# A change to a kernel

A Trainium2 kernel in Tile for eight cores. Each change is traced through the code before it is run; then its result is given, and at the end why.

## The inputs

From the reference program:

~~~python
kernel_name = 'mk_flamingo_gated_d1_seqx_r4_635fb9'
~~~

The reference program's inputs, by name, type and shape, before any split over the cores:

~~~text
x: bfloat16 [32, 128, 512]
ctx_512: bfloat16 [32, 128, 128]
g_xattn: bfloat16 [1]
g_ffn: bfloat16 [1]
L0_xattn_Wq: bfloat16 [2048, 512]
L0_xattn_w_kc_q: bfloat16 [16, 128, 384]
L0_xattn_w_kc_kv: bfloat16 [16, 128, 128]
L0_xattn_W_qr: bfloat16 [16, 384, 64]
L0_xattn_W_kr: bfloat16 [16, 128, 64]
L0_xattn_Wo: bfloat16 [512, 2048]
L0_ffn_router: bfloat16 [512, 8]
L0_ffn_w_up_gate: bfloat16 [8, 512, 704]
L0_ffn_w_down: bfloat16 [8, 352, 512]
L0_ffn_shared_w_up_gate: bfloat16 [512, 2816]
L0_ffn_shared_w_down: bfloat16 [1408, 512]
~~~

## The kernel

This version passes the check below.

~~~python
import numpy as np
import ml_dtypes
import concourse.bass as bass
from concourse import mybir
from concourse.kernels.custom_comms.mesh import tile_mesh_allgather_device
from concourse.libnrt import PhysicalAddress, get_dma_mask_from_physical, logical_to_physical_core_id
F32 = mybir.dt.float32
F16 = mybir.dt.float16
BF16 = mybir.dt.bfloat16
I32 = mybir.dt.int32
U32 = mybir.dt.uint32
ACT = mybir.ActivationFunctionType
ALU = mybir.AluOpType
AX = mybir.AxisListType
GROUPS = [list(range(8))]
NSTAT = 8
NOVF = 7
NBLK = NSTAT + NOVF
CAP = 1280.0
EPS = 1e-5
def input_shard_spec():
    all8 = ("core_a", "core_b", "hbm")
    return {
        "x": (all8, None, None),
        "ctx_512": (all8, None, None),
        "L0_xattn_Wq": (all8, None),
        "L0_xattn_w_kc_q": (all8, None, None),
        "L0_xattn_W_qr": (all8, None, None),
        "L0_xattn_w_kc_kv": (all8, None, None),
        "L0_xattn_Wo": (None, all8),
    }
def _tables():
    inv = 1.0 / 10000.0 ** (np.arange(0, 128, 2, dtype=np.float32) / 128)
    fr = np.arange(128, dtype=np.float32)[:, None] * inv[None]
    sin = np.repeat(np.sin(fr), 2, -1).astype(np.float32)
    cos = np.repeat(np.cos(fr), 2, -1).astype(np.float32)
    sinr = np.concatenate([-sin[:, :64], sin[:, 64:]], -1)
    ident = np.eye(128, dtype=np.float32)
    upper = (np.arange(128)[:, None] < np.arange(128)[None]).astype(np.float32)
    iota8 = np.tile(np.arange(8, dtype=np.float32)[None], (128, 1))
    iota16 = np.tile(np.arange(16, dtype=np.float32)[None], (128, 1))
    stat = np.tile(128.0 * np.arange(8, dtype=np.float32)[None], (128, 1))
    f32 = np.concatenate([cos, sinr, iota8, iota16, stat, 896.0 - stat], 1).astype(np.float32)
    ones = np.ones((128, 128), np.float32)
    f16 = np.concatenate([ident, upper, ones], 1).astype(np.float16)
    mask = np.zeros((8, 16, 8, 8), np.float32)
    for r in range(8):
        mask[r, :, :r, :] = 1.0
    return f32, f16, ident.astype(ml_dtypes.bfloat16), mask.reshape(8, -1)
def _root_route(arm):
    rank = arm.logical % 8
    root = logical_to_physical_core_id(arm.logical - rank, arm.node_id_4, trn_type="TRN2")
    pa = PhysicalAddress.from_phys(root, node_id=arm.node_id_4)
    legal = get_dma_mask_from_physical(arm.pa.phys, root)
    picked = [e for e in range(16) if legal >> e & 1][:8]
    assert len(picked) == 8
    return rank, {"pid": pa.pnc, "routing_id": pa.rid, "dma_engine_mask": sum(1 << e for e in picked)}
def kernel(tc, ins, outs):
    nc = tc.nc
    out = outs[0]
    f32np, f16np, idbf_np, mask_np = _tables()
    c32_d = nc.inline_tensor(f32np, name="c32tab")
    c16_d = nc.inline_tensor(f16np, name="c16tab")
    idb_d = nc.inline_tensor(idbf_np, name="idbtab")
    msk_d = nc.inline_tensor(mask_np, name="msktab")
    def act_copy(o, i):
        return nc.scalar.activation(o, i, ACT.Copy)
    def dve_copy(o, i):
        return nc.vector.tensor_copy(o, i)
    def after(later, earlier):
        tc.add_manual_dep(later.ins, earlier.ins.name, mybir.DependencyInfo(mybir.DependencyClass.Sync, mybir.DependencyReason.DATA), reason="bulk load behind the exchanges")
    with (
        tc.tile_pool(name="per", bufs=1) as per,
        tc.tile_pool(name="wst", bufs=5) as wst,
        tc.tile_pool(name="dr", bufs=1, space=bass.MemoryType.DRAM) as dr,
        tc.psum_pool(name="ps", bufs=1) as psp,
    ):
        nbuf = {"sc": 4, "cx": 2, "tp": 1, "po": 1}
        def ps(shape, dt=F32, tag="sc"):
            return psp.tile(shape, dt, name=f"ps_{tag}", tag=tag, bufs=nbuf[tag])
        pre_cm = tc.tile_pool(name="att", bufs=1)
        att = pre_cm.__enter__()
        at2_cm = tc.tile_pool(name="at2", bufs=2)
        at2 = at2_cm.__enter__()
        pre_cm2 = tc.tile_pool(name="pre", bufs=1)
        pre = pre_cm2.__enter__()
        wkq = pre.tile([128, 2, 384], BF16, name="wkq")
        nc.sync.dma_start(out=wkq[:], in_=ins["L0_xattn_w_kc_q"].rearrange("h k q -> k h q"))
        idb = per.tile([128, 128], BF16, name="idb")
        nc.scalar.dma_start(out=idb[:], in_=idb_d[:, :])
        wqr = pre.tile([128, 2, 3, 64], BF16, name="wqr")
        nc.sync.dma_start(out=wqr[:], in_=ins["L0_xattn_W_qr"].rearrange("h (j q) r -> q h j r", q=128))
        wq = pre.tile([128, 2, 512], BF16, name="wq")
        nc.scalar.dma_start(out=wq[:], in_=ins["L0_xattn_Wq"].rearrange("(h k) d -> k h d", k=128))
        c32 = per.tile([128, 296], F32, name="c32")
        nc.scalar.dma_start(out=c32[:], in_=c32_d[:, :])
        cx = pre.tile([128, 4, 128], BF16, name="cx")
        nc.sync.dma_start(out=cx[:], in_=ins["ctx_512"].rearrange("t p d -> p t d"))
        c16 = per.tile([128, 384], F16, name="c16")
        nc.scalar.dma_start(out=c16[:], in_=c16_d[:, :])
        id16 = c16[:, 0:128]
        upper = c16[:, 128:256]
        ones = c16[:, 256:384]
        cosT = c32[:, 0:128]
        sinT = c32[:, 128:256]
        iota8 = c32[:, 256:264]
        iota16 = c32[:, 264:280]
        stat8 = c32[:, 280:288]
        ovf8 = c32[:, 288:296]
        xb = per.tile([128, 4, 512], BF16, name="xb")
        for t in range(0, 4, 2):
            nc.sync.dma_start(out=xb[:, t:t + 2], in_=ins["x"][t:t + 2].rearrange("t p d -> p t d"))
        wkr = pre.tile([128, 16, 64], BF16, name="wkr")
        nc.scalar.dma_start(out=wkr[:], in_=ins["L0_xattn_W_kr"].rearrange("h d r -> d h r"))
        gsc = per.tile([128, 2], BF16, name="gsc")
        nc.scalar.dma_start(out=gsc[:, 0:1], in_=ins["g_xattn"][:].partition_broadcast(128))
        nc.scalar.dma_start(out=gsc[:, 1:2], in_=ins["g_ffn"][:].partition_broadcast(128))
        wo = pre.tile([128, 4, 256], BF16, name="wo")
        wkv = pre.tile([128, 2, 128], BF16, name="wkv")
        rtr = per.tile([128, 4, 8], BF16, name="rtr")
        msk = per.tile([16, 64], F32, name="msk")
        pid = nc.sync.partition_id()
        mh = per.tile([128, 4], F32, name="mh")
        nc.gpsimd.memset(mh[:], -0.5)
        zt = per.tile([128, 512], F16, name="zt")
        nc.gpsimd.memset(zt[:], 0.0)
        one8 = per.tile([128, 8], F32, name="one8")
        nc.gpsimd.memset(one8[:], 1.0)
        xg = dr.tile([NBLK * 128, 512], F16, name="xg")
        og = dr.tile([NBLK * 128, 512], F16, name="og")
        x1 = per.tile([128, 4, 512], F32, name="x1")
        xn2 = per.tile([128, 4, 512], F16, name="xn2")
        xn2T = per.tile([128, 4, 512], F16, name="xn2T")
        wsu = per.tile([128, 4, 2816], BF16, name="wsu")
        wsd = per.tile([128, 11, 512], BF16, name="wsd")
        th = per.tile([128, 2], F32, name="th")
        def ln_stats(src, st, t):
            nc.vector.bn_stats(st[:, t, 0:6], src)
            nc.vector.bn_aggr(st[:, t, 6:8], st[:, t, 0:6])
        def rstd_of(st, t0, t1):
            nc.vector.tensor_scalar_add(st[:, t0:t1, 8:9], st[:, t0:t1, 7:8], EPS)
            nc.gpsimd.tensor_tensor(st[:, t0:t1, 9:10], st[:, t0:t1, 8:9], mh[:, t0:t1].unsqueeze(2), ALU.pow)
        order_cm = tc.manual_schedule(engines={mybir.EngineType.PE, mybir.EngineType.Activation, mybir.EngineType.DVE, mybir.EngineType.Pool})
        order_cm.__enter__()
        warm = per.tile([128, 8], F32, name="warm")
        nc.scalar.activation(warm[:], one8[:], ACT.Exp)
        kvr = att.tile([128, 4, 128], F16, name="kvr")
        ta = pre.tile([128, 4, 128], F32, name="ta")
        tb = pre.tile([128, 4, 128], F32, name="tb")
        nc.gpsimd.tensor_tensor(ta[:], cx[:], cosT.unsqueeze(1).to_broadcast([128, 4, 128]), ALU.mult)
        wkT = pre.tile([128, 6, 128], BF16, name="wkT")
        pt = ps([128, 6, 128], BF16)
        for h in range(2):
            for j in range(3):
                nc.tensor.transpose(pt[:, h * 3 + j, :], wkq[:, h, j * 128:(j + 1) * 128], idb[:])
        dve_copy(wkT[:], pt[:])
        pp = ps([128, 2, 64])
        for h in range(2):
            for j in range(3):
                nc.tensor.matmul(pp[:, h, :], wkT[:, h * 3 + j, :], wqr[:, h, j, :], start=(j == 0), stop=(j == 2))
        ph = pre.tile([128, 2, 64], F16, name="ph")
        dve_copy(ph[:], pp[:])
        pw = ps([128, 4, 2, 64])
        for c in range(4):
            for h in range(2):
                nc.tensor.matmul(pw[:, c, h, :], wq[:, h, c * 128:(c + 1) * 128], ph[:, h, :], start=True, stop=True)
        wf_m = pre.tile([128, 512], F16, name="wf_m")
        act_copy(wf_m[:], pw[:].rearrange("p c h r -> p (c h r)"))
        wf = pre.tile([128, 8, 512], F16, name="wf")
        tile_mesh_allgather_device(tc, wf[:], wf_m[:], "R p f -> S p R f", replica_groups=GROUPS)
        st1 = pre.tile([128, 4, 10], F32, name="st1")
        xn = pre.tile([128, 4, 512], F16, name="xn")
        xnT = pre.tile([128, 4, 512], F16, name="xnT")
        nc.vector.tensor_tensor(tb[:, :, 0:64], cx[:, :, 64:128], sinT[:, 0:64].unsqueeze(1).to_broadcast([128, 4, 64]), ALU.mult)
        nc.vector.tensor_tensor(tb[:, :, 64:128], cx[:, :, 0:64], sinT[:, 64:128].unsqueeze(1).to_broadcast([128, 4, 64]), ALU.mult)
        ln_stats(xb[:, 0, :], st1, 0)
        nc.vector.tensor_tensor(kvr[:], ta[:], tb[:], ALU.add)
        ln_stats(xb[:, 1, :], st1, 1)
        rstd_of(st1, 0, 2)
        kvT = pre.tile([128, 512], F16, name="kvT")
        pt = ps([128, 512], F16, "tp")
        for b in range(4):
            nc.tensor.transpose(pt[:, b * 128:(b + 1) * 128], kvr[:, b, :], id16)
        gate = dve_copy(kvT[:], pt[:])
        after(nc.sync.dma_start(out=wo[:], in_=ins["L0_xattn_Wo"].rearrange("(c p) k -> p c k", p=128)), gate)
        after(nc.sync.dma_start(out=wkv[:], in_=ins["L0_xattn_w_kc_kv"].rearrange("h k d -> k h d")), gate)
        krT = att.tile([128, 8, 512], F16, name="krT")
        qrT = att.tile([128, 8, 512], F16, name="qrT")
        ln_stats(xb[:, 2, :], st1, 2)
        ln_stats(xb[:, 3, :], st1, 3)
        rstd_of(st1, 2, 4)
        nc.scalar.activation(th[:], gsc[:], ACT.Tanh)
        for p in range(8):
            pk = ps([128, 512], F32, "cx" if p % 3 == 2 else "sc")
            nc.tensor.matmul(pk[:], wkr[:, 2 * p:2 * p + 2, :].rearrange("d h r -> d (h r)"), kvT[:], start=True, stop=True)
            act_copy(krT[:, p, :], pk[:])
        for t in range(4):
            nc.vector.tensor_scalar(xn[:, t, :], xb[:, t, :], st1[:, t, 6:7], st1[:, t, 9:10], ALU.subtract, ALU.mult)
        for cc in range(2):
            pt = ps([128, 2, 512], F16)
            for c2 in range(2):
                c = cc * 2 + c2
                for t in range(4):
                    nc.tensor.transpose(pt[:, c2, t * 128:(t + 1) * 128], xn[:, t, c * 128:(c + 1) * 128], id16)
            (dve_copy if cc == 0 else act_copy)(xnT[:, cc * 2:cc * 2 + 2, :], pt[:])
        woT = pre.tile([128, 2, 512], BF16, name="woT")
        pt = ps([128, 2, 512], BF16)
        for h in range(2):
            for c in range(4):
                nc.tensor.transpose(pt[:, h, c * 128:(c + 1) * 128], wo[:, c, h * 128:(h + 1) * 128], idb[:])
        act_copy(woT[:], pt[:])
        g_m = pre.tile([128, 1024], F16, name="g_m")
        gw = att.tile([128, 8, 1024], F16, name="gw")
        def fold_out():
            for h in range(2):
                pg = ps([128, 512])
                nc.tensor.matmul(pg[:], wkv[:, h, :], woT[:, h, :], start=True, stop=True)
                nc.scalar.activation(g_m[:, h * 512:(h + 1) * 512], pg[:], ACT.Copy, scale=th[:, 0:1])
            tile_mesh_allgather_device(tc, gw[:], g_m[:], "R p f -> S p R f", replica_groups=GROUPS, stream="g")
        def q_rope(p, copy):
            pq = ps([128, 512], F32, "cx")
            for c in range(4):
                nc.tensor.matmul(pq[:], wf[:, p, c * 128:(c + 1) * 128], xnT[:, c, :], start=(c == 0), stop=(c == 3))
            return copy(qrT[:, p, :], pq[:])
        st2 = per.tile([128, 4, 10], F32, name="st2")
        G = [dict() for _ in range(8)]
        B = [dict() for _ in range(4)]
        def scores(i):
            b, q4 = divmod(i, 2)
            sl = slice(b * 128, (b + 1) * 128)
            g = G[i]
            g["ex"] = at2.tile([128, 8, 128], F16, name="ex", bufs=3)
            for n in ("nmx", "sm", "rc"):
                g[n] = at2.tile([128, 8], F32, name=n, bufs=3)
            g["sc"] = [ps([128, 4, 128]), ps([128, 4, 128])]
            for p4 in range(4):
                p = q4 * 4 + p4
                for h2 in range(2):
                    nc.tensor.matmul(g["sc"][h2][:, p4, :], qrT[64 * h2:64 * h2 + 64, p, sl], krT[64 * h2:64 * h2 + 64, p, sl], start=True, stop=True)
        def maxes(i):
            g = G[i]
            for h2 in range(2):
                nc.vector.tensor_reduce(g["nmx"][:, h2 * 4:h2 * 4 + 4], g["sc"][h2][:], AX.X, ALU.max, negate=True)
        def exps(i, h2):
            g = G[i]
            for p4 in range(4):
                s = h2 * 4 + p4
                nc.scalar.activation(g["ex"][:, s, :], g["sc"][h2][:, p4, :], ACT.Exp, bias=g["nmx"][:, s:s + 1], accum_out=g["sm"][:, s:s + 1])
        def normalise(i, h2):
            g = G[i]
            if h2 == 0:
                g["an"] = at2.tile([128, 8, 128], F16, name="an")
            s4 = slice(h2 * 4, h2 * 4 + 4)
            nc.vector.reciprocal(g["rc"][:, s4], g["sm"][:, s4])
            nc.gpsimd.tensor_tensor(g["an"][:, s4, :], g["ex"][:, s4, :], g["rc"][:, s4].unsqueeze(2).to_broadcast([128, 4, 128]), ALU.mult)
        def transposes(i):
            g = G[i]
            pt = ps([128, 8, 128], F16, "tp")
            for s in range(8):
                nc.tensor.transpose(pt[:, s, :], g["an"][:, s, :], id16)
            g["aT"] = at2.tile([128, 8, 128], F16, name="aT")
            dve_copy(g["aT"][:], pt[:])
        def context(i):
            b, q4 = divmod(i, 2)
            g = G[i]
            if q4 == 0:
                B[b]["ct"] = at2.tile([128, 8, 2, 128], F16, name="ct")
            g["pc"] = []
            for hf in range(2):
                pc = ps([128, 4, 128], F32, "cx")
                nc.tensor.matmul(pc[:].rearrange("p a s -> p (a s)"), kvr[:, b, :], g["aT"][:, hf * 4:hf * 4 + 4, :].rearrange("p a s -> p (a s)"), start=True, stop=True)
                g["pc"].append(pc)
        def context_out(i):
            b, q4 = divmod(i, 2)
            for hf in range(2):
                (act_copy if hf or q4 else dve_copy)(B[b]["ct"][:, q4 * 4:q4 * 4 + 4, hf, :], G[i]["pc"][hf][:])
        def outproj(i, n0, n1):
            b, q4 = divmod(i, 2)
            if q4 == 0 and n0 == 0:
                B[b]["po"] = ps([128, 512], F32, "po")
            for n in range(n0, n1):
                p, hf = q4 * 4 + n % 4, n // 4
                nc.tensor.matmul(B[b]["po"][:], B[b]["ct"][:, p, hf, :], gw[:, p, hf * 512:hf * 512 + 512], start=(q4 == 0 and n == 0), stop=(q4 == 1 and n == 7))
        def residual(b):
            nc.vector.tensor_tensor(x1[:, b, :], B[b]["po"][:], xb[:, b, :], ALU.add)
        def ln2(b):
            ln_stats(x1[:, b, :], st2, b)
            rstd_of(st2, b, b + 1)
        def ln_apply(b):
            nc.vector.tensor_scalar(xn2[:, b, :], x1[:, b, :], st2[:, b, 6:7], st2[:, b, 9:10], ALU.subtract, ALU.mult)
        def ln_transpose(b):
            B[b]["lt"] = ps([128, 4, 128], F16, "tp" if b == 3 else "cx")
            for c in range(4):
                nc.tensor.transpose(B[b]["lt"][:, c, :], xn2[:, b, c * 128:(c + 1) * 128], id16)
        def ln_transpose_out(b):
            dve_copy(xn2T[:, :, b * 128:(b + 1) * 128], B[b]["lt"][:])
        mx = per.tile([128, 4, 8], F32, name="mx")
        mi = per.tile([128, 4, 8], U32, name="mi")
        oh = per.tile([128, 4, 2, 8], F32, name="oh")
        oc = per.tile([128, 9, 8], F16, name="oc")
        nc.gpsimd.memset(oc[:, 0, :], 0.0)
        def logits(t):
            pl = ps([128, 8], F32, "tp")
            for c in range(4):
                nc.tensor.matmul(pl[:], xn2T[:, c, t * 128:(t + 1) * 128], rtr[:, c, :], start=(c == 0), stop=(c == 3))
            nc.vector.max(mx[:, t, :], pl[:])
            nc.vector.max_index(mi[:, t, :], mx[:, t, :], pl[:])
            nc.vector.tensor_tensor(oh[:, t], iota8.unsqueeze(1).to_broadcast([128, 2, 8]), mi[:, t, 0:2].unsqueeze(2).to_broadcast([128, 2, 8]), ALU.is_equal)
            nc.vector.tensor_tensor(oc[:, 5 + t, :], oh[:, t, 0], oh[:, t, 1], ALU.add)
            nc.vector.tensor_tensor(oc[:, t + 1, :], oc[:, t, :], oc[:, 5 + t, :], ALU.add)
        S = [dict() for _ in range(11)]
        def shared_mm(j, s0, s1):
            for kind in (0, 1):
                if s0 == 0:
                    S[j][kind] = ps([128, 512], F32, "cx" if j == 2 else "sc")
                z = S[j][kind]
                o = 1408 * kind + j * 128
                for c in range(4):
                    nc.tensor.matmul(z[:, s0:s1], wsu[:, c, o:o + 128], xn2T[:, c, s0:s1], start=(c == 0), stop=(c == 3))
        W = [None] * NBLK
        late = {}
        def load_block_weights(b, e, eng):
            pool = late["pool"] if b % 8 >= 5 else wst
            wb = pool.tile([128, 4 * 704 + 3 * 512], BF16, name="wb")
            W[b] = wb
            return [
                eng.dma_start(out=wb[:, 0:2816].rearrange("p (c m) -> p c m", c=4), in_=ins["L0_ffn_w_up_gate"][e, :, :].rearrange("o (c p) m -> p (o c) m", p=128)),
                eng.dma_start(out=wb[:, 2816:3840].rearrange("p (c m) -> p c m", c=2), in_=ins["L0_ffn_w_down"][e, 0:256, :].rearrange("o (c p) m -> p (o c) m", p=128)),
                eng.dma_start(out=wb[0:96, 3840:4352], in_=ins["L0_ffn_w_down"][e, 256:352, :].rearrange("o p m -> (o p) m")),
            ]
        for p in range(4):
            gate = q_rope(p, dve_copy)
            if p == 0:
                fold_out()
        bulk = [
            nc.sync.dma_start(out=wsu[:], in_=ins["L0_ffn_shared_w_up_gate"].rearrange("(c p) m -> p c m", p=128)),
            nc.sync.dma_start(out=xg[:, :].rearrange("(b p) f -> p b f", p=128), in_=zt[:].unsqueeze(1).to_broadcast([128, NBLK, 512])),
            nc.sync.dma_start(out=rtr[:], in_=ins["L0_ffn_router"].rearrange("(c p) e -> p c e", p=128)),
            nc.sync.dma_start(out=msk[:], in_=msk_d[bass.ds(pid, 1), :].rearrange("o (p f) -> (o p) f", p=16)),
        ]
        for b in range(5):
            bulk += load_block_weights(b, slice(b, b + 1), nc.sync)
        bulk.append(nc.sync.dma_start(out=wsd[:], in_=ins["L0_ffn_shared_w_down"].rearrange("(j p) n -> p j n", p=128)))
        for load in bulk:
            after(load, gate)
        scores(0)
        maxes(0)
        for p in range(4, 8):
            q_rope(p, dve_copy if p > 4 else act_copy)
        for g in range(9):
            even = g % 2 == 0
            if g >= 4 and even:
                residual((g - 4) // 2)
            if g >= 1:
                transposes(g - 1)
            if g + 1 < 8:
                scores(g + 1)
            if g < 8:
                exps(g, 0)
                normalise(g, 0)
            if g >= 2:
                outproj(g - 2, 0, 3)
            if g >= 1:
                context(g - 1)
            if g + 1 < 8:
                maxes(g + 1)
            if g >= 6 and even:
                ln_transpose_out((g - 6) // 2)
            if g < 8:
                exps(g, 1)
                normalise(g, 1)
            if g >= 1:
                context_out(g - 1)
            if g >= 6 and even:
                logits((g - 6) // 2)
            if g == 8:
                shared_mm(0, 0, 256)
            if g >= 5 and not even:
                ln_apply((g - 5) // 2)
            if g >= 2:
                outproj(g - 2, 3, 8)
            if g >= 5 and not even:
                ln_transpose((g - 5) // 2)
            if g >= 4 and even:
                ln2((g - 4) // 2)
        ln_apply(2)
        outproj(7, 0, 8)
        residual(3)
        ln_transpose(2)
        ln_transpose_out(2)
        ln2(3)
        shared_mm(1, 0, 256)
        for j in range(2):
            shared_mm(j, 256, 384)
        logits(2)
        ln_apply(3)
        shared_mm(2, 0, 384)
        ln_transpose(3)
        ln_transpose_out(3)
        shared_mm(0, 384, 512)
        logits(3)
        for j in range(1, 3):
            shared_mm(j, 384, 512)
        pre_cm2.__exit__(None, None, None)
        order_cm.__exit__(None, None, None)
        at2_cm.__exit__(None, None, None)
        pre_cm.__exit__(None, None, None)
        with tc.tile_pool(name="moe", bufs=1) as moe, tc.tile_pool(name="blk", bufs=3) as blk, tc.tile_pool(name="wst2", bufs=3) as wst2:
            late["pool"] = wst2
            for b in range(5, 8):
                load_block_weights(b, slice(b, b + 1), nc.sync)
            hsT = moe.tile([128, 11, 512], F16, name="hsT")
            def shared_act(j, spare_dve=False):
                sg = blk.tile([128, 512], F16, name="sg")
                nc.scalar.activation(sg[:], S[j][0][:], ACT.Silu)
                if spare_dve:
                    su = blk.tile([128, 512], F16, name="su")
                    act_copy(su[:], S[j][1][:])
                    nc.gpsimd.tensor_tensor(hsT[:, j, :], su[:], sg[:], ALU.mult)
                else:
                    nc.vector.tensor_tensor(hsT[:, j, :], S[j][1][:], sg[:], ALU.mult)
            for j in range(3):
                shared_act(j, True)
            pr = ps([128, 5, 8], F32, "po")
            nc.tensor.matmul(pr[:, 4, :], ones, oc[:, 4, :], start=True, stop=True)
            nc.tensor.matmul(pr[:, 0:4, :].rearrange("p a e -> p (a e)"), ones, oc[:, 0:4, :].rearrange("p a e -> p (a e)"), start=True, stop=False)
            nc.tensor.matmul(pr[:, 0:4, :].rearrange("p a e -> p (a e)"), upper, oc[:, 5:9, :].rearrange("p a e -> p (a e)"), start=False, stop=True)
            shared_mm(3, 0, 512)
            rk = moe.tile([128, 5, 8], F32, name="rk")
            dve_copy(rk[:], pr[:])
            cnt = rk[:, 4, :]
            nb = moe.tile([128, 4, 8], F32, name="nb")
            rks = moe.tile([128, 4, 8], F32, name="rks")
            sl4 = moe.tile([128, 4, 8], F32, name="sl4")
            tmp = moe.tile([128, 4, 2, 8], F32, name="tmp")
            sli = moe.tile([128, 8], I32, name="sli")
            nc.vector.tensor_scalar(nb[:, 0, :], cnt, 128.0, None, ALU.is_gt)
            nc.vector.tensor_tensor(rks[:], rk[:, 0:4, :], stat8.unsqueeze(1).to_broadcast([128, 4, 8]), ALU.add)
            for j in range(2, 4):
                nc.vector.scalar_tensor_tensor(nb[:, 0, :], cnt, 128.0 * j, nb[:, 0, :], ALU.is_gt, ALU.add)
            nc.vector.tensor_tensor_scan(nb[:, 1, :], one8[:], nb[:, 0, :], 0.0, ALU.mult, ALU.add)
            nc.vector.tensor_tensor(nb[:, 2, :], nb[:, 1, :], nb[:, 0, :], ALU.subtract)
            nc.vector.scalar_tensor_tensor(nb[:, 3, :], nb[:, 2, :], 128.0, ovf8, ALU.mult, ALU.add)
            nc.vector.scalar_tensor_tensor(sl4[:], rk[:, 0:4, :], 127.5, nb[:, 3, :].unsqueeze(1).to_broadcast([128, 4, 8]), ALU.is_ge, ALU.mult)
            nc.vector.tensor_tensor(sl4[:], sl4[:], rks[:], ALU.add)
            nc.vector.tensor_tensor(tmp[:], oh[:], sl4[:].unsqueeze(2).to_broadcast([128, 4, 2, 8]), ALU.mult)
            with nc.allow_low_precision("whole slot numbers below 1920"):
                nc.vector.tensor_reduce(sli[:], tmp[:].rearrange("p t k e -> p (t k) e"), AX.X, ALU.add)
            scat = []
            for t in range(4):
                for k in range(2):
                    i = nc.gpsimd.indirect_dma_start(
                        out=xg[:, :], out_offset=bass.IndirectOffsetOnAxis(ap=sli[:, t * 2 + k:t * 2 + k + 1], axis=0),
                        in_=xn2[:, t, :], in_offset=None)
                    for j in scat:
                        tc.declare_no_dep(i.ins, j.ins, reason="rows of distinct slots")
                    scat.append(i)
            be = moe.tile([128, 8, 8], F32, name="be")
            nc.vector.tensor_tensor(be[:], iota16[:, 0:8].unsqueeze(2).to_broadcast([128, 8, 8]), nb[:, 1, :].unsqueeze(1).to_broadcast([128, 8, 8]), ALU.is_ge)
            bef = moe.tile([128, 8], F32, name="bef")
            nc.vector.tensor_reduce(bef[:], be[:], AX.X, ALU.add)
            bei = moe.tile([128, 8], I32, name="bei")
            nc.vector.tensor_scalar(bei[:], bef[:], 7.0, None, ALU.min)
            shared_act(3, True)
            cm = moe.tile([16, 8], F32, name="cm")
            dve_copy(cm[:], rk[0:16, 4, :])
            call = moe.tile([16, 8, 8], F32, name="call")
            tile_mesh_allgather_device(tc, call[:], cm[:], "R p f -> S p R f", replica_groups=GROUPS)
            for j in range(4, 11):
                shared_mm(j, 0, 512)
                shared_act(j)
            XB, XT, HT = {}, [None] * NBLK, [None] * NBLK
            def load_xg(q):
                n = min(2, NBLK - 2 * q)
                XB[q] = blk.tile([128, 2, 512], F16, name="xgb", bufs=4)
                nc.sync.dma_start(out=XB[q][:, 0:n, :], in_=xg[q * 256:q * 256 + n * 128, :].rearrange("(b p) f -> p b f", p=128))
            def stage_a(b):
                pt = ps([128, 4, 128], F16, "tp")
                for c in range(4):
                    nc.tensor.transpose(pt[:, c, :], XB[b // 2][:, b % 2, c * 128:(c + 1) * 128], id16)
                XT[b] = blk.tile([128, 4, 128], F16, name="xgT")
                dve_copy(XT[b][:], pt[:])
            def stage_b(b):
                wb = W[b]
                pgt = ps([128, 3, 128])
                pup = ps([128, 3, 128])
                for half, pz in ((0, pgt), (1, pup)):
                    for j in range(3):
                        for c in range(4):
                            o = c * 704 + half * 352 + j * 128
                            nc.tensor.matmul(pz[:, j, :], wb[:, o:o + 128], XT[b][:, c, :], start=(c == 0), stop=(c == 3))
                sgb = blk.tile([128, 3, 128], F16, name="sgb")
                nc.scalar.activation(sgb[:], pgt[:], ACT.Silu)
                HT[b] = blk.tile([128, 3, 128], F16, name="hT")
                nc.vector.tensor_tensor(HT[b][:], pup[:], sgb[:], ALU.mult)
            def stage_c(b):
                wb = W[b]
                pd = ps([128, 512], F32, "cx")
                for j in range(3):
                    k = 128 if j < 2 else 96
                    nc.tensor.matmul(pd[:], HT[b][0:k, j, :], wb[0:k, 2816 + j * 512:2816 + (j + 1) * 512], start=(j == 0), stop=(j == 2))
                ob = blk.tile([128, 512], F16, name="ob")
                act_copy(ob[:], pd[:])
                nc.scalar.dma_start(out=og[b * 128:(b + 1) * 128, :], in_=ob[:])
            for q in range(4):
                load_xg(q)
            stage_a(0)
            stage_a(1)
            for b in range(NBLK):
                if b % 2 == 0 and b // 2 + 4 < 8:
                    load_xg(b // 2 + 4)
                if b + 8 < NBLK:
                    j = b
                    e = nc.sync.value_load(bei[0:1, j:j + 1], min_val=0, max_val=7)
                    load_block_weights(b + 8, bass.ds(e, 1), nc.sync)
                stage_b(b)
                if b + 2 < NBLK:
                    stage_a(b + 2)
                if b >= 1:
                    stage_c(b - 1)
            stage_c(NBLK - 1)
            cmk = moe.tile([16, 8, 8], F32, name="cmk")
            nc.vector.tensor_tensor(cmk[:], call[:], msk[:].rearrange("p (r e) -> p r e", r=8), ALU.mult)
            cps = moe.tile([16, 8], F32, name="cps")
            nc.vector.tensor_reduce(cps[:], cmk[:].rearrange("p r e -> p e r"), AX.X, ALU.add)
            e0 = moe.tile([16, 128], F32, name="e0")
            nc.vector.memset(e0[:], 0.0625)
            pv = ps([128, 8], F32, "po")
            nc.tensor.matmul(pv[:], e0[:], cps[:], start=True, stop=True)
            gp = moe.tile([128, 4, 8], F32, name="gp")
            nc.vector.tensor_tensor(gp[:], rk[:, 0:4, :], pv[:].unsqueeze(1).to_broadcast([128, 4, 8]), ALU.add)
            nc.vector.tensor_scalar(gp[:], gp[:], CAP - 0.5, None, ALU.is_lt)
            nc.vector.tensor_tensor(tmp[:], oh[:], gp[:].unsqueeze(2).to_broadcast([128, 4, 2, 8]), ALU.mult)
            vld = moe.tile([128, 4, 2], F32, name="vld")
            nc.vector.tensor_reduce(vld[:].rearrange("p t k -> p (t k)"), tmp[:].rearrange("p t k e -> p (t k) e"), AX.X, ALU.add)
            dl = moe.tile([128, 4], F32, name="dl")
            nc.vector.tensor_tensor(dl[:], mx[:, :, 0], mx[:, :, 1], ALU.subtract)
            tz = moe.tile([128, 4], F32, name="tz")
            nc.scalar.activation(tz[:], dl[:], ACT.Tanh, scale=0.5)
            wt = moe.tile([128, 4, 2], F32, name="wt")
            nc.vector.tensor_scalar(wt[:, :, 0], tz[:], 0.5, 0.5, ALU.mult, ALU.add)
            nc.vector.tensor_scalar(wt[:, :, 1], tz[:], -0.5, 0.5, ALU.mult, ALU.add)
            nc.vector.tensor_tensor(wt[:], wt[:], vld[:], ALU.mult)
            nc.vector.tensor_scalar(wt[:], wt[:], th[:, 1:2], None, ALU.mult)
            ok = {}
            for t in range(4):
                for k in range(2):
                    ok[t, k] = moe.tile([128, 512], F16, name=f"ok{t}{k}")
                    nc.gpsimd.indirect_dma_start(
                        out=ok[t, k][:], out_offset=None, in_=og[:, :],
                        in_offset=bass.IndirectOffsetOnAxis(ap=sli[:, t * 2 + k:t * 2 + k + 1], axis=0))
            fin = moe.tile([128, 4, 512], BF16, name="fin")
            every = moe.tile([128, 4, 8, 512], BF16, name="every")
            with tc.collective(replica_groups=GROUPS, shared_outs=[every[:]], sems=4) as cc:
                pd = []
                for t in range(4):
                    pd.append(ps([128, 512]))
                    for j in range(11):
                        nc.tensor.matmul(pd[t][:], hsT[:, j, t * 128:(t + 1) * 128], wsd[:, j, :], start=(j == 0), stop=(j == 10))
                for t in range(4):
                    acc = x1[:, t, :]
                    steps = [(pd[t][:], th[:, 1:2]), (ok[t, 0][:], wt[:, t, 0:1]), (ok[t, 1][:], wt[:, t, 1:2])]
                    if t >= 2:
                        steps = steps[1:] + steps[:1]
                    for i, (v, w) in enumerate(steps):
                        nc.vector.scalar_tensor_tensor(acc if i < 2 else fin[:, t, :], v, w, acc, ALU.mult, ALU.add)
                    for arm in tc.SwitchCoreId([mybir.EngineType.Pool, mybir.EngineType.SP]):
                        rank, route = _root_route(arm)
                        cc.remote_dma(every[:, t, rank, :], fin[:, t, :], remote_sem=cc.sems[t], **route)
                        if rank == 0:
                            cc.wait_inc(cc.sems[t], 64, acquire=[every[:, t]])
                            nc.sync.dma_start(out=out.rearrange("(r t) p f -> p r t f", t=4)[:, :, t, :], in_=every[:, t])
~~~

## The check

Each version is built for the chip and then run in the instruction-level simulator with its race detector on. The run must end, and the outputs must be finite and agree with the reference within bounds. A version can fail by a data race, a semaphore race, a deadlock, NaN or inf, wrong values, a read of memory that it has not written, or a refusal by the build. The simulator fills memory that was never written with NaN and refuses most reads of bytes that still belong to an earlier tile. Tile gives a tile its slot at its first write; tiles of one tag take their slots in the order in which the code first writes them, while other ready work may be reordered; a deadlock over slots is found when the kernel is built. The race detector takes semaphore waits and drains, with what follows from them, as order. Queue order serves between TensorE's matmuls and transposes, except in the row-tile case below; on another engine it does not order a compute instruction's write after an earlier compute instruction's read, whatever the distance. It also counts as data races, when nothing orders them, two engines on one PSUM bank and 32-partition quadrant, reads included; two matmuls from different row tiles of one tiling mode into one bank and quadrant; and two Pool instructions in which different Q7 cores both read or both write the same 16 partitions, the cores being counted from each operand's start partition. A wait on an engine's compute instruction covers its earlier compute instructions. Most reads of SBUF or PSUM bytes last written under another tensor's name are refused, padding included.

## Change 1, to the kernel above

~~~diff
--- before.py
+++ after.py
@@ -40,7 +40,7 @@
     iota8 = np.tile(np.arange(8, dtype=np.float32)[None], (128, 1))
     iota16 = np.tile(np.arange(16, dtype=np.float32)[None], (128, 1))
     stat = np.tile(128.0 * np.arange(8, dtype=np.float32)[None], (128, 1))
-    f32 = np.concatenate([cos, sinr, iota8, iota16, stat, 896.0 - stat], 1).astype(np.float32)
+    f32 = np.concatenate([cos, sinr, iota8, iota16, stat, 896.0 - stat, 4.0 * stat], 1).astype(np.float32)
     ones = np.ones((128, 128), np.float32)
     f16 = np.concatenate([ident, upper, ones], 1).astype(np.float16)
     mask = np.zeros((8, 16, 8, 8), np.float32)
@@ -92,7 +92,7 @@
         nc.sync.dma_start(out=wqr[:], in_=ins["L0_xattn_W_qr"].rearrange("h (j q) r -> q h j r", q=128))
         wq = pre.tile([128, 2, 512], BF16, name="wq")
         nc.scalar.dma_start(out=wq[:], in_=ins["L0_xattn_Wq"].rearrange("(h k) d -> k h d", k=128))
-        c32 = per.tile([128, 296], F32, name="c32")
+        c32 = per.tile([128, 304], F32, name="c32")
         nc.scalar.dma_start(out=c32[:], in_=c32_d[:, :])
         cx = pre.tile([128, 4, 128], BF16, name="cx")
         nc.sync.dma_start(out=cx[:], in_=ins["ctx_512"].rearrange("t p d -> p t d"))
@@ -107,6 +107,7 @@
         iota16 = c32[:, 264:280]
         stat8 = c32[:, 280:288]
         ovf8 = c32[:, 288:296]
+        base8 = c32[:, 296:304]
         xb = per.tile([128, 4, 512], BF16, name="xb")
         for t in range(0, 4, 2):
             nc.sync.dma_start(out=xb[:, t:t + 2], in_=ins["x"][t:t + 2].rearrange("t p d -> p t d"))
@@ -122,11 +123,9 @@
         pid = nc.sync.partition_id()
         mh = per.tile([128, 4], F32, name="mh")
         nc.gpsimd.memset(mh[:], -0.5)
-        zt = per.tile([128, 512], F16, name="zt")
-        nc.gpsimd.memset(zt[:], 0.0)
         one8 = per.tile([128, 8], F32, name="one8")
         nc.gpsimd.memset(one8[:], 1.0)
-        xg = dr.tile([NBLK * 128, 512], F16, name="xg")
+        xg = dr.tile([32 * 128, 512], F16, name="xg")
         og = dr.tile([NBLK * 128, 512], F16, name="og")
         x1 = per.tile([128, 4, 512], F32, name="x1")
         xn2 = per.tile([128, 4, 512], F16, name="xn2")
@@ -298,16 +297,39 @@
         mi = per.tile([128, 4, 8], U32, name="mi")
         oh = per.tile([128, 4, 2, 8], F32, name="oh")
         oc = per.tile([128, 9, 8], F16, name="oc")
-        nc.gpsimd.memset(oc[:, 0, :], 0.0)
+        nc.gpsimd.tensor_scalar(oc[:, 0, :], iota8, 4.0, None, ALU.mult)
+        rk = per.tile([128, 5, 8], F32, name="rk")
+        slx = per.tile([128, 8], I32, name="slx")
+        tmpx = per.tile([128, 4, 2, 8], F32, name="tmpx")
+        scat = []
         def logits(t):
-            pl = ps([128, 8], F32, "tp")
+            pl = ps([128, 2, 8], F32, "tp")
             for c in range(4):
-                nc.tensor.matmul(pl[:], xn2T[:, c, t * 128:(t + 1) * 128], rtr[:, c, :], start=(c == 0), stop=(c == 3))
-            nc.vector.max(mx[:, t, :], pl[:])
-            nc.vector.max_index(mi[:, t, :], mx[:, t, :], pl[:])
+                nc.tensor.matmul(pl[:, 0, :], xn2T[:, c, t * 128:(t + 1) * 128], rtr[:, c, :], start=(c == 0), stop=(c == 3))
+            if t == 1:
+                ranks(0, pl[:, 1, :])
+            nc.vector.max(mx[:, t, :], pl[:, 0, :])
+            nc.vector.max_index(mi[:, t, :], mx[:, t, :], pl[:, 0, :])
+            if t == 1:
+                dispatch(0, pl[:, 1, :])
             nc.vector.tensor_tensor(oh[:, t], iota8.unsqueeze(1).to_broadcast([128, 2, 8]), mi[:, t, 0:2].unsqueeze(2).to_broadcast([128, 2, 8]), ALU.is_equal)
             nc.vector.tensor_tensor(oc[:, 5 + t, :], oh[:, t, 0], oh[:, t, 1], ALU.add)
             nc.vector.tensor_tensor(oc[:, t + 1, :], oc[:, t, :], oc[:, 5 + t, :], ALU.add)
+        def ranks(t, pr):
+            nc.tensor.matmul(pr, ones, oc[:, t, :], start=True, stop=False)
+            nc.tensor.matmul(pr, upper, oc[:, 5 + t, :], start=False, stop=True)
+        def dispatch(t, pr):
+            nc.vector.tensor_tensor(tmpx[:, t], oh[:, t], pr.unsqueeze(1).to_broadcast([128, 2, 8]), ALU.mult)
+            with nc.allow_low_precision("whole slot numbers below 4096"):
+                nc.vector.tensor_reduce(slx[:, 2 * t:2 * t + 2], tmpx[:, t], AX.X, ALU.add)
+            for k in range(2):
+                i = nc.gpsimd.indirect_dma_start(
+                    out=xg[:, :], out_offset=bass.IndirectOffsetOnAxis(ap=slx[:, t * 2 + k:t * 2 + k + 1], axis=0),
+                    in_=xn2[:, t, :], in_offset=None)
+                for j in scat:
+                    tc.declare_no_dep(i.ins, j.ins, reason="rows of distinct slots")
+                scat.append(i)
+            nc.vector.tensor_tensor(rk[:, t, :], pr, base8, ALU.subtract)
         S = [dict() for _ in range(11)]
         def shared_mm(j, s0, s1):
             for kind in (0, 1):
@@ -334,7 +356,6 @@
                 fold_out()
         bulk = [
             nc.sync.dma_start(out=wsu[:], in_=ins["L0_ffn_shared_w_up_gate"].rearrange("(c p) m -> p c m", p=128)),
-            nc.sync.dma_start(out=xg[:, :].rearrange("(b p) f -> p b f", p=128), in_=zt[:].unsqueeze(1).to_broadcast([128, NBLK, 512])),
             nc.sync.dma_start(out=rtr[:], in_=ins["L0_ffn_router"].rearrange("(c p) e -> p c e", p=128)),
             nc.sync.dma_start(out=msk[:], in_=msk_d[bass.ds(pid, 1), :].rearrange("o (p f) -> (o p) f", p=16)),
         ]
@@ -387,20 +408,28 @@
         outproj(7, 0, 8)
         residual(3)
         ln_transpose(2)
+        ln2(3)
+        pr = ps([128, 4, 8], F32, "po")
+        ranks(1, pr[:, 1, :])
         ln_transpose_out(2)
-        ln2(3)
         shared_mm(1, 0, 256)
+        dispatch(1, pr[:, 1, :])
+        ln_apply(3)
         for j in range(2):
             shared_mm(j, 256, 384)
-        logits(2)
-        ln_apply(3)
-        shared_mm(2, 0, 384)
         ln_transpose(3)
         ln_transpose_out(3)
+        logits(2)
+        shared_mm(2, 0, 384)
         shared_mm(0, 384, 512)
         logits(3)
-        for j in range(1, 3):
-            shared_mm(j, 384, 512)
+        ranks(2, pr[:, 2, :])
+        dispatch(2, pr[:, 2, :])
+        shared_mm(1, 384, 512)
+        ranks(3, pr[:, 3, :])
+        dispatch(3, pr[:, 3, :])
+        nc.tensor.matmul(pr[:, 0, :], ones, oc[:, 4, :], start=True, stop=True)
+        shared_mm(2, 384, 512)
         pre_cm2.__exit__(None, None, None)
         order_cm.__exit__(None, None, None)
         at2_cm.__exit__(None, None, None)
@@ -421,13 +450,8 @@
                     nc.vector.tensor_tensor(hsT[:, j, :], S[j][1][:], sg[:], ALU.mult)
             for j in range(3):
                 shared_act(j, True)
-            pr = ps([128, 5, 8], F32, "po")
-            nc.tensor.matmul(pr[:, 4, :], ones, oc[:, 4, :], start=True, stop=True)
-            nc.tensor.matmul(pr[:, 0:4, :].rearrange("p a e -> p (a e)"), ones, oc[:, 0:4, :].rearrange("p a e -> p (a e)"), start=True, stop=False)
-            nc.tensor.matmul(pr[:, 0:4, :].rearrange("p a e -> p (a e)"), upper, oc[:, 5:9, :].rearrange("p a e -> p (a e)"), start=False, stop=True)
+            nc.vector.tensor_tensor(rk[:, 4, :], pr[:, 0, :], base8, ALU.subtract)
             shared_mm(3, 0, 512)
-            rk = moe.tile([128, 5, 8], F32, name="rk")
-            dve_copy(rk[:], pr[:])
             cnt = rk[:, 4, :]
             nb = moe.tile([128, 4, 8], F32, name="nb")
             rks = moe.tile([128, 4, 8], F32, name="rks")
@@ -446,21 +470,21 @@
             nc.vector.tensor_tensor(tmp[:], oh[:], sl4[:].unsqueeze(2).to_broadcast([128, 4, 2, 8]), ALU.mult)
             with nc.allow_low_precision("whole slot numbers below 1920"):
                 nc.vector.tensor_reduce(sli[:], tmp[:].rearrange("p t k e -> p (t k) e"), AX.X, ALU.add)
-            scat = []
-            for t in range(4):
-                for k in range(2):
-                    i = nc.gpsimd.indirect_dma_start(
-                        out=xg[:, :], out_offset=bass.IndirectOffsetOnAxis(ap=sli[:, t * 2 + k:t * 2 + k + 1], axis=0),
-                        in_=xn2[:, t, :], in_offset=None)
-                    for j in scat:
-                        tc.declare_no_dep(i.ins, j.ins, reason="rows of distinct slots")
-                    scat.append(i)
             be = moe.tile([128, 8, 8], F32, name="be")
             nc.vector.tensor_tensor(be[:], iota16[:, 0:8].unsqueeze(2).to_broadcast([128, 8, 8]), nb[:, 1, :].unsqueeze(1).to_broadcast([128, 8, 8]), ALU.is_ge)
             bef = moe.tile([128, 8], F32, name="bef")
             nc.vector.tensor_reduce(bef[:], be[:], AX.X, ALU.add)
             bei = moe.tile([128, 8], I32, name="bei")
             nc.vector.tensor_scalar(bei[:], bef[:], 7.0, None, ALU.min)
+            nb4 = moe.tile([128, 8], F32, name="nb4")
+            nc.vector.tensor_scalar(nb4[:], nb[:, 0, :], -1.0, 4.0, ALU.mult, ALU.add)
+            bq = moe.tile([128, 8, 8], F32, name="bq")
+            nc.vector.tensor_tensor(bq[:], be[:], nb4[:].unsqueeze(1).to_broadcast([128, 8, 8]), ALU.mult)
+            qf = moe.tile([128, 8], F32, name="qf")
+            nc.vector.tensor_reduce(qf[:], bq[:], AX.X, ALU.add)
+            nc.vector.scalar_tensor_tensor(qf[:], qf[:], 1.0, iota8, ALU.add, ALU.add)
+            qi = moe.tile([128, 8], I32, name="qi")
+            nc.vector.tensor_scalar(qi[:], qf[:], 31.0, 128.0, ALU.min, ALU.mult)
             shared_act(3, True)
             cm = moe.tile([16, 8], F32, name="cm")
             dve_copy(cm[:], rk[0:16, 4, :])
@@ -470,14 +494,21 @@
                 shared_mm(j, 0, 512)
                 shared_act(j)
             XB, XT, HT = {}, [None] * NBLK, [None] * NBLK
+            xg4 = xg[:, :].rearrange("(e q p) f -> p e q f", q=4, p=128)
             def load_xg(q):
-                n = min(2, NBLK - 2 * q)
-                XB[q] = blk.tile([128, 2, 512], F16, name="xgb", bufs=4)
-                nc.sync.dma_start(out=XB[q][:, 0:n, :], in_=xg[q * 256:q * 256 + n * 128, :].rearrange("(b p) f -> p b f", p=128))
+                XB[2 * q] = XB[2 * q + 1] = blk.tile([128, 2, 512], F16, name="xgb", bufs=4)
+                if q < 4:
+                    nc.sync.dma_start(out=XB[2 * q][:], in_=xg4[:, 2 * q:2 * q + 2, 0, :])
+                else:
+                    for b in range(2 * q, min(2 * q + 2, NBLK)):
+                        load_ovf(b)
+            def load_ovf(b):
+                o = nc.sync.value_load(qi[0:1, b - 8:b - 7], min_val=0, max_val=31 * 128)
+                nc.sync.dma_start(out=XB[b][:, b % 2, :], in_=xg[bass.ds(o, 128), :])
             def stage_a(b):
                 pt = ps([128, 4, 128], F16, "tp")
                 for c in range(4):
-                    nc.tensor.transpose(pt[:, c, :], XB[b // 2][:, b % 2, c * 128:(c + 1) * 128], id16)
+                    nc.tensor.transpose(pt[:, c, :], XB[b][:, b % 2, c * 128:(c + 1) * 128], id16)
                 XT[b] = blk.tile([128, 4, 128], F16, name="xgT")
                 dve_copy(XT[b][:], pt[:])
             def stage_b(b):
~~~

### Trace

1. The diff, hunk by hunk.
 - `_tables`: the table gains `4.0 * stat`, making 304 columns.
 - `c32` grows to [128, 304], and `base8 = c32[:, 296:304]` is new.
 - `zt` and its memset go. `xg` grows from 15*128 to 32*128 rows of DRAM.
 - `oc[:, 0, :]` becomes `4*iota8` on Pool. `rk`, `slx`, `tmpx` join `per`. `logits` takes a [128, 2, 8] `tp` tile. `ranks` and `dispatch` are new, with the row scatters moved into them.
 - `bulk` loses the DMA that wrote zeros over all of `xg`.
 - The tail of the ordered region is reordered. `pr` (tag `po`) is written there, one rank group for each of token tiles 1 to 3.
 - The expert phase loses the old rank matmuls, `rk` tile and scatters. `nb4`, `bq`, `qf`, `qi` are added.
 - `load_xg` reads block 0 of each expert through `xg4`. `load_ovf` reads at a register offset. `stage_a` indexes `XB[b]`.

2. Table widths: 128 + 128 + 8 + 16 + 8 + 8 + 8 = 304, which matches the tile. `base8` is 512·e, because `stat` is 128·e. Closed.

3. Slot arithmetic. `nc.gpsimd.tensor_scalar(oc[:, 0, :], iota8, 4.0, None, ALU.mult)` puts 4e on every partition. It reads and writes SBUF only, so Pool may run it. `ones` sums 128 partitions, giving 512e, and `upper` adds the earlier rows. For tile t, `oc[:, t, :]` also carries the picks of tiles 0..t-1. The result is 512e + rank, at most 4095, exact in fp32 PSUM. F16 holds 28 plus at most 4 picks exactly. One expert can receive at most 512 tokens, which is its 4 blocks, so slots are distinct. Closed by `xg = dr.tile([32 * 128, 512], F16, name="xg")`.

4. Does the second group in the bank of `pl` damage the logits? The Trainium skill's PSUM page says a first matmul clears `has_written` bits over the bank and not its data. The logits group has already received its last matmul when `ranks(0, pl[:, 1, :])` opens, so nothing accumulates there later. Both groups precede `nc.vector.max` in program order, and Tile serialises PE against DVE by bank. `oc[:, 5, :]` was written by `logits(0)` at g = 6, two groups earlier. Closed.

5. `pr` in tag `po`, which has one slot. Its predecessor is `B[3]["po"]`, last read by `residual(3)`, which precedes `ranks(1, ...)`. `ranks(1)` needs `oc[:, 1]` and `oc[:, 6]`, written at g = 8. `ranks(2)` follows `logits(2)` and `logits(3)`; `ranks(3)` waits for the bank reads of `dispatch(2)`; the count matmul into `pr[:, 0, :]` waits for those of `dispatch(3)`. Every DVE predecessor stands earlier in written order, so no cycle forms. Each group stops before the next opens. `pv`, the next `po` tile, comes long after `rk[:, 4, :]` is formed. Closed.

6. Does the reorder of `tp`, `cx` or Pool work block? `ln_transpose(3)` takes `tp` after `logits(1)` and `dispatch(0)` release it. `logits(2)` takes it after `ln_transpose_out(3)`, then `logits(3)`. `shared_mm(2, 0, 384)` takes both `cx` slots after `ln_transpose_out(2)`, and reads columns below 384, covered by `ln_transpose_out(0)` to `ln_transpose_out(2)`. On Pool, `ln2(3)`'s pow stands before the scatters of `dispatch(1)`, so `ln_apply(3)` is not behind them. Closed.

7. `dispatch` operands: `tmpx[:, t]` multiplies SBUF `oh` by one PSUM input, which is legal on DVE. The reduction [128, 2, 8] to [128, 2] is inside `allow_low_precision`. Scatter sources `xn2[:, t, :]` are written by `ln_apply(t)` earlier. `rk[:, t, :]` subtracts `base8` and leaves the rank the old code had. `rk[:, 4, :]` is the total, from `oc[:, 4]`. Closed.

8. Overflow blocks. For overflow block j of expert E, `be` is 1 for e < E, so the sum of 4 - nb is 4E minus the overflow blocks before E. Adding 1 and j gives 4E + 1 + local index, the correct block. For j past the last overflow block, all eight entries are 1, so the value is 32 - total + 1 + j, at least 33, clamped by `31.0, ALU.min` to 31 and then 3968. Rows 3968 to 4095 are in bounds. `qi[0:1, b - 8:b - 7]` runs over columns 0 to 6 of 8. Closed for indices.

9. `XB` trips: q = 0 writes both halves of one tile; q = 4 writes blocks 8 and 9; q = 7 writes only b = 14 into half 0, the half that `stage_a(14)` reads. `bufs=4` is unchanged. SBUF shrinks overall: `zt` frees 1024 bytes, against a few hundred added. Closed.

10. Who writes the rows that the block loads read? The removed line was `out=xg[:, :].rearrange("(b p) f -> p b f", p=128)), in_=zt[:]...`, covering every row. The only writers left are the eight scatters: 4·2·128 = 1024 rows out of 4096. At q = 0, `in_=xg4[:, 2 * q:2 * q + 2, 0, :]` reads rows 0..127 and 512..639 in full, and q = 3 reads experts 6 and 7 likewise. Expert e has written only rows 512e to 512e + count - 1.

11. Could every read row be written? The counts of eight experts sum to 1024, a mean of 128. Only if all eight equal exactly 128 are the first blocks full. Even then there is no overflow, and all seven `load_ovf` calls read block 31, which holds expert 7's rows 384 to 511 and is unwritten unless its count exceeds 384. If some expert exceeds 128, another falls short of 128 and its first block has unwritten rows. So unwritten rows are read for every possible routing.

12. What happens to those rows? They hold NaN fill. The load brings them into `XB`, `nc.tensor.transpose(pt[:, c, :], XB[b][:, b % 2, ...], id16)` moves them into `XT`, then the up and gate matmuls, Silu and the product follow. NaN stays in the columns of the empty slots, and `og` receives it only in rows that no `sli` names. The gather therefore may return finite rows, and `fin` may be finite. But the check fails a version for reading memory it has not written, and NaN travels through PE, ACT and DVE on the way. Confinement of NaN to unused rows does not close the suspicion.

13. Order of scatters and loads: the scatters name all of `xg[:, :]` as output, so each load depends on all eight. `declare_no_dep` covers only scatter against scatter, whose slots are distinct. No race follows.

14. Weighing. Slot arithmetic, bank order, tags and bounds all close. One fault remains, certain on every schedule: with the zero fill gone, empty `xg` rows reach compute as fill. Since unwritten memory is filled with NaN, and the refusal described is for bytes of an earlier tile, the failure should show as NaN on the way, at the first transposes or products of an under-full expert block. A report as an unwritten read is the near alternative. Forecast: failure by NaN.

Verdict before the run: it produces NaN or inf (chance of passing: 7 in 100).

### Result

The version produced NaN or inf.

~~~text
concourse.bass_interp.WorkerFailure: Worker process crashed during simulation: 1 (exit code 1), 2 (exit code 1), 3 (exit code 1), 4 (exit code 1), 5 (exit code 1), 6 (exit code 1), 7 (exit code 1), 8 (exit code 1)
Worker 1 raised bass_rust.NonfiniteError: xg_146 has 50688 nan elements, 38.671875%
(The other workers' errors are in this exception's `raised`, and on stderr.)
~~~

## Trying a fix

Steps 10 to 12 found this fault. In the message, `xg_146` with 50688 NaN elements at 38.671875% means 131072 elements read: one `load_xg` pair of 256 rows, 99 of them never scattered. The repair must zero all 4096 rows before the scatters.

~~~diff
--- before.py
+++ after.py
@@ -124,4 +124,6 @@
         mh = per.tile([128, 4], F32, name="mh")
         nc.gpsimd.memset(mh[:], -0.5)
+        zt = pre.tile([128, 512], F16, name="zt")
+        nc.gpsimd.memset(zt[:], 0.0)
         one8 = per.tile([128, 8], F32, name="one8")
         nc.gpsimd.memset(one8[:], 1.0)
@@ -357,4 +359,5 @@
         bulk = [
             nc.sync.dma_start(out=wsu[:], in_=ins["L0_ffn_shared_w_up_gate"].rearrange("(c p) m -> p c m", p=128)),
+            nc.sync.dma_start(out=xg[:, :].rearrange("(b p) f -> p b f", p=128), in_=zt[:].unsqueeze(1).to_broadcast([128, 32, 512])),
             nc.sync.dma_start(out=rtr[:], in_=ins["L0_ffn_router"].rearrange("(c p) e -> p c e", p=128)),
             nc.sync.dma_start(out=msk[:], in_=msk_d[bass.ds(pid, 1), :].rearrange("o (p f) -> (o p) f", p=16)),
~~~

The fill covers all 32 blocks, the clamped block 31 included, and precedes every scatter, so each load reads zeros or token rows. Putting `zt` in `per` would leave the expert phase about 32 bytes over 208 KiB by count. In `pre` its 1024 bytes are freed before that phase, while the earlier phase has ample room. The scatters now wait for the fill, but nothing the fill needs waits for them. A second, hidden fault in the register-offset loads is the main risk. Chance of passing: 85 in 100.

The patched version passed the check.

The run confirms that zeroing all 4096 rows before the scatters is enough; no chip run was made. The patch cures the fault. It gives up the change's removal of the fill, which now covers 32 blocks instead of 15, and the early scatters wait for it. The byte count against `zt` in `per` was not tested; no other place needs mending.

## Why change 1 failed

The deciding rule comes from the check: a row of float DRAM that was never written holds NaN, and a version whose block load reads it fails, even where no later result would use that row. Before the change, the DMA that broadcast `zt` over `xg` protected these loads. It wrote every block that `load_xg` could name, so an under-full block held token rows and zeros.

On a chip only the checker objects: leftover bytes would sit in empty slots, whose `og` rows no `sli` entry names (not run).

The trace in hindsight. Steps 10 and 11 decided it. Step 5 is false in "`oc[:, 1]` and `oc[:, 6]`, written at g = 8": `oc[:, 1]` is written by `logits(0)` at g = 6, only `oc[:, 6]` at g = 8; the order still holds. Step 14 is false in "at the first transposes or products": the message names `xg`, with a count that fits a pair load, before those rows reach a transpose. Step 12's passage through PE, ACT and DVE was therefore not reached. The patched version settles the doubts on slots, bank groups, tags and overflow indices for the simulator only; it keeps those lines unchanged.

To carry over. When a change removes a whole-buffer fill or enlarges a scatter target, compare the rows the scatters can write with the rows every later block load reads, empty slots and clamped overflow blocks included.
